# A change to a kernel

A Trainium2 kernel in raw Bass. Each change is traced through the code before it is run; then its result is given, and at the end why.

## The inputs

From the reference program:

~~~python
kernel_name = 'mk_gnn_preln_d2_gnn_r8_868b84'
~~~

The reference program's inputs, by name, type and shape:

~~~text
x: float32 [10000, 64]
src: int32 [160000]
dst: int32 [160000]
edge_attr_64: float32 [160000, 64]
L0_gnn_encW: float32 [64, 64]
L0_gnn_encb: float32 [64]
L0_gnn_eencW: float32 [64, 64]
L0_gnn_eencb: float32 [64]
L0_gnn_convW1: float32 [4, 64, 128]
L0_gnn_convb1: float32 [4, 128]
L0_gnn_convLnG: float32 [4, 128]
L0_gnn_convLnB: float32 [4, 128]
L0_gnn_convW2: float32 [4, 128, 64]
L0_gnn_convb2: float32 [4, 64]
L0_gnn_t: float32 [4]
L0_gnn_normG: float32 [4, 64]
L0_gnn_normB: float32 [4, 64]
L0_gnn_linW: float32 [64, 64]
L0_gnn_linb: float32 [64]
L1_gnn_WQ: float32 [64, 64]
L1_gnn_bQ: float32 [64]
L1_gnn_WK: float32 [64, 64]
L1_gnn_bK: float32 [64]
L1_gnn_WE: float32 [64, 64]
L1_gnn_bE: float32 [64]
L1_gnn_WV: float32 [64, 64]
L1_gnn_bV: float32 [64]
~~~

## The kernel

This version passes the check below. Parts that the changes do not touch are left out, as marked.

~~~python
from contextlib import ExitStack
import concourse.bass as bass
from concourse import mybir
N, E, D = 10000, 160000, 64
L, H = 4, 8
P = 128
EP = E // P
T = 25
NCH = EP // T
NPAIR = NCH // 2
NP = 125
NJ = N // NP
G = 4
NG = NJ // G
NGP = NG // 2
W = T + 1
WM = T + 2
HB = 128
HR = -(-N // HB)
BIG = 1.0e30
EPS, LN_EPS = 1e-7, 1e-5
C = 2
GATH = 16 * T
NGATH = 16 * G
INV_SQRT_HD = (D // H) ** -0.5
F32, I32, BF16 = mybir.dt.float32, mybir.dt.int32, mybir.dt.bfloat16
ALU, ACT, AX = mybir.AluOpType, mybir.ActivationFunctionType, mybir.AxisListType
def gnn_kernel(nc, a, out):
    ctx = ExitStack()
    with ctx:
        def sb(name, shape, dt=F32):
            return ctx.enter_context(nc.sbuf_tensor(name, shape, dt))
        def sem(name):
            return ctx.enter_context(nc.semaphore(name))
        def dram(name, shape, dt=F32):
            return nc.dram_tensor(name, shape, dt, kind="Internal").ap()
        def flat(t):
            return t[:, :, :].rearrange("p a b -> p (a b)")
        def groups(t, c):
            return t.rearrange("p (g c) -> p g c", c=c)
# ... lines 41 to 56 left out
        x_res = x_all[0:NP, :]
# ... lines 58 to 60 left out
        zeros = sb("zeros", [P, T * D // 4])
        eew = sb("eew", [D + 1, D])
        wew = sb("wew", [D + 1, D])
        encw = sb("encw", [D + 1, D])
# ... lines 65 to 69 left out
        b2 = sb("b2", [NP, L * D])
# ... lines 71 to 79 left out
        idx = [sb(f"idx{s}", [P, T], I32) for s in range(2)]
# ... lines 81 to 87 left out
        wbuf = sb("wbuf", [P, D, T])
        ebuf = sb("ebuf", [P, D, W])
# ... lines 90 to 92 left out
        nscan = sb("nscan", [P, D, W])
# ... lines 94 to 99 left out
        qs = [flat(r)[:, T * D:2 * T * D].rearrange("p (t c) -> p t c", c=D) for r in rows]
# ... lines 101 to 118 left out
        xnew = [groups(flat(rows[s])[0:NP, G * D:2 * G * D], D) for s in range(2)]
        kvq = [groups(flat(rows[s])[0:NP, 2 * G * D:5 * G * D], 3 * D) for s in range(2)]
        recd = groups(flat(zbuf)[0:NP, 0:G * D], D)
        h0 = groups(flat(zbuf)[0:NP, G * D:2 * G * D], D)
        h0T = sb("h0T", [D + 1, G * P])
        sqb = groups(flat(mbuf[0])[0:NP, 0:2 * G * D], 2 * D)
        hn = groups(flat(mbuf[1])[0:NP, 0:2 * G * D], 2 * D)
        hrT = flat(wbuf)[:, 0:G * P]
        lnx = groups(flat(dscan)[0:NP, 0:G * D], D)
        lnsq = groups(flat(dscan)[0:NP, G * D:2 * G * D], D)
        ss, std, rstd = (sb(n, [NP, G]) for n in ("ss", "std", "rstd"))
        mu, ss2, std2, rstd2 = (sb(n, [NP, G]) for n in ("mu", "ss2", "std2", "rstd2"))
        PS = ctx.enter_context(nc.psum_tensor("PS", [P, 4096], F32))
        ea = [PS[:, s * 2048:s * 2048 + T * D].rearrange("p (t c) -> p t c", c=D) for s in range(2)]
        psT = PS[0:D, 0:G * P].rearrange("p (g c) -> p g c", c=P)
        psH = PS[0:NP, 1024:1024 + G * 2 * D].rearrange("p (g c) -> p g c", c=2 * D)
        psN = PS[:, 2048:2048 + G * P].rearrange("p (g c) -> p g c", c=P)
        psX = PS[0:NP, 3072:3072 + G * D].rearrange("p (g c) -> p g c", c=D)
        psK = PS[0:NP, 1024:1024 + G * 256].rearrange("p (g c) -> p g c", c=256)
        psA, psB = PS[:, 3712:3840], PS[:, 3840:3968]
        psA2, psB2 = PS[:, 1664:1792], PS[:, 1792:1920]
        psHist, psOff, psOrd = PS[0:HR, 1664:1792], PS[0:NP, 1792:1793], PS[0:1, 1793:1794]
        dst_i = flat(wbuf)[:, 0:EP].bitcast(I32)
        dst_f = flat(mbuf[0])[:, 0:EP]
        ne_f = flat(mbuf[1])[:, 0:EP]
        tmp_i = flat(nscan)[:, 0:EP].bitcast(I32)
        iota_i = flat(smax)[:, 0:HB].bitcast(I32)
        pcol_i = flat(smax)[:, HB:HB + 1].bitcast(I32)
        dprev = flat(smax)[:, HB + 1:HB + 2].bitcast(I32)
        col = [flat(smax)[:, HB + 2 + n:HB + 3 + n] for n in range(6)]
        wbc = flat(smax)[:, 2 * HB:3 * HB]
        nrow = flat(smax)[0:1, 3 * HB:3 * HB + 2 * D]
        used = [0]
        def part(floats):
            used[0] += floats
            return x_all[:, used[0] - floats:used[0]]
# ... lines 155 to 162 left out
        row_f, same, after = (flat(lbuf)[:, n * P:(n + 1) * P] for n in (2, 3, 4))
# ... lines 164 to 181 left out
        xtab_v = xtab.rearrange("(p j) c -> p j c", p=NP)
# ... lines 183 to 186 left out
        qst_v = qstart.rearrange("(p e) c -> p (e c)", p=P)
        qst_t = qstart.rearrange("(p e) c -> p e c", p=P)
        cnt_v = cnttab.rearrange("a b -> (a b)")[0:N].rearrange("(p j) -> p j", p=NP)
        x3 = x_res.rearrange("p (j c) -> p j c", c=D)
        w_in, x_in, dst_in = sem("w_in"), sem("x_in"), sem("dst_in")
        pool_pro, dve_pro = sem("pool_pro"), sem("dve_pro")
        qzero, const_out, cnt_out, cnt_in = (sem(n) for n in "qzero const_out cnt_out cnt_in".split())
# ... lines 194 to 201 left out
        idx_in = [sem(f"idx_in{s}") for s in range(2)]
        gathered = [sem(f"gathered{s}") for s in range(2)]
        stored = [sem(f"stored{s}") for s in range(2)]
        ea_done, z_done, m_done, l_done, flag_done = (sem(n) for n in "ea_done z_done m_done l_done flag_done".split())
        s_done, w_done, hadd_done, hred_done, hmax_done, cs_done = (
            sem(n) for n in "s_done w_done hadd_done hred_done hmax_done cs_done".split())
        er_done, fr_done, e_done, f_done = (sem(n) for n in "er_done fr_done e_done f_done".split())
        me_done, d_done, n_done, cd_done, cn_done, rows_done = (
            sem(n) for n in "me_done d_done n_done cd_done cn_done rows_done".split())
        reset_done, bias_done = sem("reset_done"), sem("bias_done")
        tail_done, br_pe, br_dve, br_act = (sem(n) for n in "tail_done br_pe br_dve br_act".split())
        head_in, head_out = sem("head_in"), sem("head_out")
        nd_in = [sem(f"nd_in{s}") for s in range(2)]
        xold_in = [sem(f"xold_in{s}") for s in range(2)]
        xnew_out = [sem(f"xnew_out{s}") for s in range(2)]
        rec_done, agg_done, h0_done, h0T_done, h0c_done, hw1_done, sq_done, ss_done, std_done, rstd_done = (
# ... lines 218 to 222 left out
        p_ln, p_std, p_h, p_hT, p_hc, p_x, p_new = (
            sem(n) for n in "p_ln p_std p_h p_hT p_hc p_x p_new".split())
        p_out = [sem(f"p_out{s}") for s in range(2)]
# ... lines 226 to 231 left out
        qs_in = [sem(f"qs_in{s}") for s in range(2)]
        ms_out = [sem(f"ms_out{s}") for s in range(2)]
        keep_done, qv_done, qsc_done, qc_done, kq_done, sr_done, c1_done, c2_done, ex_done, msg_done, ssc_done, sc_done, ro_done = (
            sem(n) for n in ("keep_done qv_done qsc_done qc_done kq_done sr_done c1_done c2_done ex_done msg_done "
                             "ssc_done sc_done ro_done").split())
# ... lines 237 to 241 left out
        LNK = 7
        TILES = E // P
        SOK = 9
        BRK = 13
        NW = 20
        block = ctx.enter_context(nc.Block())
        held = {e: sem(f"held_{e}") for e in ("sp", "pool", "act", "pe", "dve")}
        def hold(eng, name):
            eng.sem_inc(held[name], 1)
        @block.sync
        def _(sp):
            sp.dma_start(dst_i, dst_v).then_inc(dst_in, 16)
            sp.wait_ge(dve_pro, 1)
            sp.dma_start(dprev[1:P, :], dst_v[0:P - 1, EP - 1:EP], allow_slow_non_contiguous=True).then_inc(dst_in, 16)
# ... lines 256 to 282 left out
            with sp.If(flag > 0):
                sp.dma_start(place_v, zeros[0:NP, 0:NJ].bitcast(I32)).then_inc(so_tab, 16)
                sp.wait_ge(so_tab, 16)
                for moves in (False, True):
                    with sp.Fori(0, TILES // 2) as i:
                        sp.wait_ge(so_free, i * 2 + (TILES + 1 if moves else 1))
                        hold(sp, "sp")
                        two = bass.ds(i * 2, 2)
                        sp.dma_start(edge[:, :, D + 1].bitcast(I32), node_t[:, two], allow_slow_non_contiguous=True).then_inc(so_in, 16)
                        sp.dma_start(row_i.rearrange("p k n -> p (k n)"), a["dst"][bass.ds(i * (2 * P), 2 * P)].partition_broadcast(P)).then_inc(so_in, 16)
                        if moves:
                            sp.dma_start(edge[:, :, D].bitcast(I32), src_t[:, two], allow_slow_non_contiguous=True).then_inc(so_in, 16)
                            sp.dma_start(edge[:, :, 0:D], attr_t[:, two, :]).then_inc(so_in, 16)
                    if not moves:
# ... lines 297 to 302 left out
                with sp.Fori(0, NCH) as c:
                    sp.dma_start(sorted_rows, edges_v[:, bass.ds(c * T, T), :]).then_inc(so_rows, 16)
                    sp.wait_ge(so_copied, c + 1)
                    sp.dma_start(attrT_s[:, c, :], attr[0][0:D, :]).then_inc(so_out, 16)
                    sp.dma_start(src_s[:, bass.ds(c * T, T)], idx[0][:, :]).then_inc(so_out, 16)
                    sp.dma_start(dst_s[:, bass.ds(c * T, T)], idx[1][:, :]).then_inc(so_out, 16)
                    sp.wait_ge(so_out, c * 48 + 48)
                    hold(sp, "sp")
                sp.dma_start(dst_i, dst_s).then_inc(so_back, 16)
                sp.dma_start(dprev[1:P, :], dst_s[0:P - 1, EP - 1:EP], allow_slow_non_contiguous=True).then_inc(so_back, 16)
            with sp.Fori(0, NGP) as i:
                for s in range(2):
                    q = sp.snap(i * 2 + s)
                    sp.wait_ge(p_new, q + 1 + C)
                    sp.dma_start(xtab_v[:, bass.ds(q * G, G), :], xnew[s]).then_inc(p_out[s], 16)
            def load_chunk(c, g, u, s):
                for came, attrs, srcs in ((flag < 1, attrT, src_v), (flag > 0, attrT_s, src_s)):
                    with sp.If(came):
                        sp.wait_ge(ea_done, g + 1)
                        sp.dma_start(attr[s][0:D, :], attrs[:, c, :]).then_inc(attr_in[s], 16)
                        sp.wait_ge(z_done, g + 1)
                        sp.dma_start(idx[s][:, :], srcs[:, bass.ds(c * T, T)]).then_inc(idx_in[s], 16)
            def load_group(layer, j, s):
                sp.wait_ge(h0_done, layer * NG + (j * 2 + s + 1))
                sp.dma_start(xold[s], xtab_v[:, bass.ds((j * 2 + s) * G, G), :]).then_inc(xold_in[s], 16)
            def store_group(layer, j, s):
                sp.wait_ge(xnew_done, layer * NG + j * 2 + s + 1)
                sp.dma_start(xtab_v[:, bass.ds((j * 2 + s) * G, G), :], xnew[s]).then_inc(xnew_out[s], 16)
            with sp.Fori(0, L) as layer:
                with sp.Fori(0, NPAIR) as i:
                    for s in range(2):
                        c = sp.snap(i * 2 + s)
                        load_chunk(c, sp.snap(layer * NCH + c), sp.snap(layer * NPAIR + i), s)
                        with sp.If(layer < 1):
                            sp.dma_start(qst_v[:, bass.ds(c * (T * D), T * D)].rearrange("p (n f) -> p n f", n=4),
                                         zeros[:, :].unsqueeze(1).to_broadcast([P, 4, T * D // 4])).then_inc(qzero, 16)
                with sp.If(layer < 1):
                    sp.wait_ge(counted, NCH + C)
                    sp.dma_start(cnttab, counts[:, :]).then_inc(cnt_out, 16)
                    sp.wait_ge(cnt_out, 16)
                    sp.dma_start(cnt, cnt_v).then_inc(cnt_in, 16)
                for s in range(2):
                    sp.wait_ge(stored[s], layer * (16 * NPAIR) + 16 * (NPAIR + 1))
                for j in range(4):
                    load_group(layer, j // 2, j % 2)
                with sp.Fori(2, NGP) as j:
                    for s in range(2):
                        load_group(layer, j, s)
# ... lines 351 to 353 left out
            def load_x(q, s):
                sp.wait_ge(q_x1, q + 1)
                hold(sp, "sp")
                sp.dma_start(xold[s], xtab_v[:, bass.ds(q * G, G), :]).then_inc(q_in[s], 16)
                sp.dma_start(xnew[s], x_v[:, bass.ds(q * G, G), :]).then_inc(q_in[s], 16)
            for s in range(2):
                sp.wait_ge(xnew_out[s], 16 * (L * NGP + 1))
            for q in range(2):
                load_x(q, q)
            with sp.Fori(0, NGP - 1) as i:
                for s in range(2):
                    q = sp.snap(i * 2 + s)
                    load_x(q + 2, s)
            for s in range(2):
                sp.wait_ge(q_sc[s], NGP * NGATH)
                sp.wait_ge(q_out[s], NGP * 32 + 32)
            with sp.Fori(0, NPAIR) as i:
                for s in range(2):
                    c = sp.snap(i * 2 + s)
                    load_chunk(c, sp.snap(c + L * NCH), sp.snap(i + L * NPAIR), s)
                    sp.wait_ge(qv_done, c + 1)
                    sp.dma_start(qs[s], qst_t[:, bass.ds(c * T, T), :]).then_inc(qs_in[s], 16)
            for s in range(2):
                sp.wait_ge(ms_out[s], 16 * (NPAIR + 1))
            with sp.Fori(0, NGP) as j:
                for s in range(2):
                    sp.wait_ge(o_done, j * 2 + s + 1 + C)
                    sp.dma_start(out_v[:, bass.ds((j * 2 + s) * G, G), :], xnew[s]).then_inc(o_out[s], 16)
            for s in range(2):
                sp.wait_ge(o_out[s], 16 * (NGP + 1))
        @block.gpsimd
        def _(pool):
# ... lines 386 to 388 left out
            pool.iota(iota_i, pattern=[[1, HB]], base=0, channel_multiplier=0).then_inc(pool_pro, 1)
            pool.iota(pcol_i, pattern=[[0, 1]], base=EP - 1, channel_multiplier=EP).then_inc(pool_pro, 1)
            pool.wait_ge(pool_pro, 4)
            pool.affine_select(out=ident[:, :], in_=ident[:, :], compare_op=ALU.not_equal, fill=1.0, base=0,
# ... lines 393 to 416 left out
            for s in range(2):
                pool.wait_ge(p_out[s], 16 * (NGP + 1))
            with pool.Fori(0, L) as layer:
                with pool.Fori(0, NPAIR) as i:
# ... lines 421 to 459 left out
            for s in range(2):
                pool.wait_ge(q_out[s], NGP * 32 + 32)
            pool.indirect_dma_start(qhead[:, :], None, qtab,
                                    bass.IndirectOffsetOnAxis(ap=dsthead[:, :], axis=0)).then_inc(qhead_in, 16)
            with pool.Fori(0, NPAIR) as i:
                for s in range(2):
                    pool.wait_ge(idx_in[s], i * 16 + (16 + 16 * L * NPAIR))
                    pool.wait_ge(msg_done, i * 2 + s + 1)
                    hold(pool, "pool")
                    for k in range(T):
                        pool.indirect_dma_start(kvg[s][:, k, :], None, kvtab,
                                                bass.IndirectOffsetOnAxis(ap=idx[s][:, k:k + 1], axis=0)).then_inc(gathered[s], 16)
            for s in range(2):
                pool.wait_ge(ms_out[s], 16 * (NPAIR + 1))
            pool.indirect_dma_start(headnd[:, 0:D], None, msrows,
                                    bass.IndirectOffsetOnAxis(ap=hidx[:, :], axis=0)).then_inc(mhead_in, 16)
# ... lines 476 to 485 left out
        def _(act):
# ... lines 487 to 489 left out
                act.sem_inc(stored[s], 16)
                act.sem_inc(ms_out[s], 16)
            act.sem_inc(p_new, C)
            def root(q):
                act.wait_ge(p_ln, q * LNK + 5)
                act.activation(std2[:, :], ss2[:, :], ACT.Sqrt, bias=epscol[0:NP, :], scale=1.0 / D).then_inc(p_std, 1)
            def encoded(q, u, s, following):
                act.wait_ge(p_hT, q + 1 + C)
                act.activation(h0T[0:D, :].rearrange("p (g c) -> p g c", c=P)[:, :, 0:NP], psT[:, :, 0:NP], ACT.Copy).then_inc(p_hc, 1)
                if following:
                    root(q + 1)
                act.wait_ge(p_x, q + 1)
                act.wait_ge(p_out[s], u * 16 + 16)
                hold(act, "act")
                act.activation(xnew[s], psX, ACT.Copy).then_inc(p_new, 1)
            root(0)
            with act.Fori(0, NGP - 1) as i:
                for s in range(2):
                    encoded(act.snap(i * 2 + s), i, s, True)
            for s in range(2):
                encoded(NG - 2 + s, NGP - 1, s, s == 0)
            def flags_and_logits(c, g, s, layer):
                act.wait_ge(s_done, g + C)
                act.activation(flagx[:, :, 1:T + 1],
                               start_f[:, bass.ds(c * T + 1, T)].unsqueeze(1).to_broadcast([P, D, T]),
                               ACT.Copy, scale=-BIG).then_inc(flag_done, 1)
                act.wait_ge(m_done, g + 1 + C)
                act.wait_ge(cs_done, g + C)
                hold(act, "act")
                act.activation(lbuf[:, :, 1:T + 1], mbuf[s][:, :, :], ACT.Copy, scale=tcol[:, bass.ds(layer, 1)]).then_inc(l_done, 1)
            def exponentials(g):
                act.wait_ge(w_done, g + 1 + C)
                act.wait_ge(cn_done, g + C)
                act.activation(ebuf[:, :, 1:W], wbuf[:, :, :], ACT.Relu, scale=-1.0).then_inc(er_done, 1)
                act.activation(fbuf[:, :, 1:W], wbuf[:, :, :], ACT.Relu).then_inc(fr_done, 1)
                act.wait_ge(er_done, g + 1 + C)
                act.activation(ebuf[:, :, 1:W], ebuf[:, :, 1:W], ACT.Exp, scale=-1.0).then_inc(e_done, 1)
                act.wait_ge(fr_done, g + 1 + C)
                act.activation(fbuf[:, :, 1:W], fbuf[:, :, 1:W], ACT.Exp, scale=-1.0).then_inc(f_done, 1)
            def store_rows(c, g, u, s):
                act.wait_ge(n_done, g + 1 + C)
                act.wait_ge(stored[s], u * 16 + 16)
                act.activation(rows[s][:, :, 0:D].rearrange("p t c -> p c t"), nscan[:, :, 1:W], ACT.Copy)
                act.activation(rows[s][:, :, D:2 * D].rearrange("p t c -> p c t"), dscan[:, :, 1:W], ACT.Copy).then_inc(rows_done, 1)
                act.wait_ge(rows_done, g + 1 + C)
                act.dma_start(nd_v[:, bass.ds(c * T, T), :], rows[s][:, :, :]).then_inc(stored[s], 16)
            with act.Fori(0, L) as layer:
                g0 = act.snap(layer * NCH)
                u0 = act.snap(layer * NPAIR)
                act.wait_ge(reset_done, layer + 1)
                flags_and_logits(0, g0, 0, layer)
                exponentials(g0)
# ... lines 542 to 557 left out
                def transposed(q):
                    act.wait_ge(h0T_done, q + 1)
                    act.activation(h0T[0:D, :].rearrange("p (g c) -> p g c", c=P)[:, :, 0:NP], psT[:, :, 0:NP], ACT.Copy).then_inc(h0c_done, 1)
                def squares(q):
                    act.wait_ge(hw1_done, q + 1)
                    act.activation(sqb, psH, ACT.Square).then_inc(sq_done, 1)
                    act.wait_ge(ss_done, q + 1)
                    act.activation(std[:, :], ss[:, :], ACT.Sqrt, bias=epscol[0:NP, :], scale=1.0 / (2 * D)).then_inc(std_done, 1)
                def normed():
                    for k in range(G):
                        ins = act.activation(hn[:, k, :], psH[:, k, :], ACT.Copy, scale=rstd[:, k:k + 1])
                    ins.then_inc(hn_done, 1)
                def hidden(q):
                    act.wait_ge(hnT_done, q + 1)
                    hold(act, "act")
                    act.activation(hrT.rearrange("p (g c) -> p g c", c=P)[:, :, 0:NP], psN[:, :, 0:NP], ACT.Relu,
                                   bias=lnb[:, bass.ds(layer, 1)], scale=lng[:, bass.ds(layer, 1)]).then_inc(hr_done, 1)
                def residual_squares(j, q):
                    act.wait_ge(xadd_done, q + 1 + C)
                    hold(act, "act")
                    act.activation(lnsq, x3[:, bass.ds(j * G, G), :], ACT.Square).then_inc(sq2_done, 1)
                def residual_std(q):
                    act.wait_ge(ss2_done, q + 1)
                    act.activation(std2[:, :], ss2[:, :], ACT.Sqrt, bias=epscol[0:NP, :], scale=1.0 / D).then_inc(std2_done, 1)
# ... lines 582 to 607 left out
            def x_T(q):
                act.wait_ge(q_hT, q + 1)
                act.activation(h0T[0:D, :].rearrange("p (g c) -> p g c", c=P)[:, :, 0:NP], psT[:, :, 0:NP], ACT.Copy).then_inc(q_hc, 1)
            def x1_std(q):
                act.wait_ge(q_ln, q * LNK + 5)
                act.activation(std2[:, :], ss2[:, :], ACT.Sqrt, bias=epscol[0:NP, :], scale=1.0 / D).then_inc(q_std, 1)
            def h_T(q):
                act.wait_ge(q_h2T, q + 1 + C)
                act.activation(hrT[0:D, :].rearrange("p (g c) -> p g c", c=P)[:, :, 0:NP], psT[:, :, 0:NP], ACT.Copy).then_inc(q_h2c, 1)
            def store_kvq(q, u, s):
                act.wait_ge(q_kvq, q + 1)
                act.wait_ge(q_out[s], u * 32 + 32)
                act.wait_ge(q_free, q + 1)
                hold(act, "act")
                act.activation(kvq[s], psK[:, :, 0:3 * D], ACT.Copy).then_inc(q_kc, 1)
                act.wait_ge(q_kc, q + 1 + C)
                act.dma_start(kvtab_v[:, bass.ds(q * G, G), :], kvq[s][:, :, 0:2 * D]).then_inc(q_out[s], 16)
                act.dma_start(qtab_v[:, bass.ds(q * G, G), :], kvq[s][:, :, 2 * D:3 * D]).then_inc(q_out[s], 16)
# ... lines 626 to 641 left out
            with act.Fori(0, NPAIR) as i:
                for s in range(2):
                    c = act.snap(i * 2 + s)
                    act.wait_ge(ssc_done, c + C)
                    act.activation(keepx[:, :, 1:W], start_f[:, bass.ds(c * T, T)].unsqueeze(1).to_broadcast([P, D, T]),
                                   ACT.Copy, bias=1.0, scale=-1.0).then_inc(keep_done, 1)
                    act.wait_ge(qs_in[s], i * 16 + 16)
                    act.wait_ge(qsc_done, c + C)
                    act.activation(ebuf[:, :, 1:W], qs[s].rearrange("p t c -> p c t"), ACT.Copy).then_inc(qv_done, 1)
                    act.wait_ge(c2_done, c + 1)
                    act.activation(score[:, :, :], score[:, :, :], ACT.Exp).then_inc(ex_done, 1)
                    act.wait_ge(ssc_done, c + 1 + C)
                    act.wait_ge(ms_out[s], i * 16 + 16)
                    act.activation(msout[s].rearrange("p t c -> p c t"), nscan[:, :, 1:W], ACT.Copy).then_inc(ro_done, 1)
                    act.wait_ge(ro_done, c + 1 + C)
                    act.dma_start(ms_v[:, bass.ds(c * T, T), :], msout[s]).then_inc(ms_out[s], 16)
        @block.tensor
        def _(pe):
            pe.sem_inc(ea_done, C)
            pe.sem_inc(p_hT, C)
            def transposes(out, rows_, last):
                hold(pe, "pe")
                for k in range(G):
                    ins = pe.transpose(out[:, k, 0:NP], rows_[:, k, :], ident[0:NP, 0:NP])
                ins.then_inc(last, 1)
            pe.wait_ge(dve_pro, 3)
            pe.matmul(psOrd, col[1], col[1], start=True, stop=True).then_inc(ordered, 1)
            pe.wait_ge(pool_pro, 6)
            pe.wait_ge(dve_pro, 4)
            flag = pe.value_load(unsorted[0:1, 0:1], min_val=0, max_val=P)
            with pe.If(flag > 0):
                pe.wait_ge(so_scan, 1)
                pe.matmul(psOff, tri[0:NP, 0:NP], place_f[:, NJ - 1:NJ], start=True, stop=True).then_inc(so_off, 1)
                with pe.Fori(0, NCH) as c:
                    pe.wait_ge(so_rows, c * 16 + 16)
                    hold(pe, "pe")
                    for k in range(T):
                        ins = pe.transpose(psS[:, k * P:(k + 1) * P], sorted_rows[:, k, 0:D], ident[:, :])
                    ins.then_inc(so_T, 1)
            pe.wait_ge(w_in, 16 * (NW + 5))
            with pe.Fori(0, NG) as q:
                pe.wait_ge(p_h, q + 1)
                transposes(psT, h0, p_hT)
                pe.wait_ge(p_hc, q + 1)
                pe.wait_ge(p_new, q + C)
                hold(pe, "pe")
                for k in range(G):
                    ins = pe.matmul(psX[:, k, :], h0T[:, k * P:k * P + NP], encw[:, :], start=True, stop=True)
                ins.then_inc(p_x, 1)
            pe.wait_ge(dve_pro, 5)
            pe.matmul(psA, wbc, ident[:, :], start=True, stop=True).then_inc(passT, 1)
            def edge_terms(g, u, s, weight):
                pe.wait_ge(attr_in[s], u * 16 + 16)
                pe.wait_ge(z_done, g + 1)
                for k in range(T):
                    ins = pe.matmul(ea[s][:, k, :], attr[s][:, k * P:(k + 1) * P], weight[:, :], start=True, stop=True)
                ins.then_inc(ea_done, 1)
            with pe.Fori(0, L) as layer:
# ... lines 700 to 712 left out
                with pe.If(layer < 1):
                    pe.wait_ge(tables, 1)
                    pe.matmul(psOff, tri[0:NP, 0:NP], cum[:, NJ - 1:NJ], start=True, stop=True).then_inc(offs, 1)
                pe.wait_ge(tail_done, layer + 1)
                pe.wait_ge(cn_done, layer * NCH + NCH + C)
                pe.transpose(psA, tailr[:, :, :].rearrange("p a c -> p (a c)"), ident[:, :])
                pe.transpose(psB, rows[1][:, T - 1, :], ident[:, :]).then_inc(br_pe, 1)
# ... lines 720 to 722 left out
                def sums_T(q):
                    pe.wait_ge(h0_done, q + 1 + C)
                    transposes(psT, h0, h0T_done)
                def times_w1(q):
                    pe.wait_ge(h0c_done, q + 1)
                    for k in range(G):
                        ins = pe.matmul(psH[:, k, :], h0T[:, k * P:k * P + NP], w1[:, bass.ds(layer * (2 * D), 2 * D)], start=True, stop=True)
                    ins.then_inc(hw1_done, 1)
                def hidden_T(q):
                    pe.wait_ge(hn_done, q + 1)
                    transposes(psN, hn, hnT_done)
                def times_w2(q):
                    pe.wait_ge(hr_done, q + 1)
                    pe.wait_ge(xadd_done, q + C)
                    hold(pe, "pe")
                    for k in range(G):
                        ins = pe.matmul(psX[:, k, :], hrT[:, k * P:k * P + NP], w2[:, bass.ds(layer * D, D)], start=True, stop=True)
                    ins.then_inc(hw2_done, 1)
# ... lines 741 to 757 left out
            def x_T(u, s):
                pe.wait_ge(q_in[s], u * 32 + 32)
                transposes(psT, xold[s], q_hT)
            def times_lin(q):
                pe.wait_ge(q_hc, q + 1)
                pe.wait_ge(q_x1, q + C)
                hold(pe, "pe")
                for k in range(G):
                    ins = pe.matmul(psX[:, k, :], h0T[:, k * P:k * P + NP], linw[:, :], start=True, stop=True)
                ins.then_inc(q_lin, 1)
            def h_T(q):
                pe.wait_ge(q_h, q + 1)
                transposes(psT, h0, q_h2T)
            def times_kvq(q):
                pe.wait_ge(q_h2c, q + 1)
                pe.wait_ge(q_kc, q + C)
                hold(pe, "pe")
                for k in range(G):
                    ins = pe.matmul(psK[:, k, 0:3 * D], hrT[0:D + 1, k * P:k * P + NP], kvqw[:, :], start=True, stop=True)
                ins.then_inc(q_kvq, 1)
# ... lines 778 to 795 left out
            with pe.Fori(0, NPAIR) as i:
                for s in range(2):
                    edge_terms(pe.snap(i * 2 + (s + L * NCH)), pe.snap(i + L * NPAIR), s, wew)
            pe.wait_ge(ro_done, NCH + C)
            pe.transpose(psA[0:D, :], msout[1][:, T - 1, :], ident[:, :]).then_inc(b_pe, 1)
            pe.wait_ge(b_dve, 1)
            pe.transpose(psB2[:, 0:D], xsc[0:D, 0:P], ident[0:D, 0:D]).then_inc(b_pe, 1)
        @block.vector
        def _(v):
# ... lines 805 to 813 left out
            def link(ins):
                count[0] += 1
                ins.then_inc(chain, 1)
                v.wait_ge(chain, count[0])
            def signal(ins):
                count[1] += 1
                ins.then_inc(dve_pro, 1)
                v.wait_ge(dve_pro, count[1])
            signal(v.memset(dprev, -1))
            v.memset(zeros[:, :], 0.0)
            v.memset(nrow[:, 0:D], 0.0)
            signal(v.memset(nrow[:, D:2 * D], 1.0))
            v.memset(h0T[D:D + 1, :], 1.0)
            v.memset(rsc[:, 0:1], -BIG)
            v.memset(xsc[:, 0:1], 0.0)
            link(v.memset(epscol[:, :], LN_EPS))
            v.wait_ge(dst_in, 32)
            link(v.tensor_copy(dst_f, dst_i))
            link(v.tensor_copy(col[0], dprev))
# ... lines 833 to 847 left out
                            def place_step(ins):
                                step[0] += 1
                                ins.then_inc(so_steps, 1)
                                v.wait_ge(so_steps, n * SOK + step[0])
                                hold(v, "dve")
# ... lines 853 to 945 left out
            def one_hots(c):
                v.tensor_tensor(oh_hi, hi_b[:, bass.ds(c * T, T)].unsqueeze(2).to_broadcast([P, T, HR]),
                                iota_b[:, 0:HR].unsqueeze(1).to_broadcast([P, T, HR]), ALU.is_equal)
                v.tensor_tensor(oh_lo, lo_b[:, bass.ds(c * T, T)].unsqueeze(2).to_broadcast([P, T, HB]),
                                iota_b.unsqueeze(1).to_broadcast([P, T, HB]), ALU.is_equal).then_inc(onehots, 1)
            def add_counts(c):
                v.wait_ge(counted, c + C)
                v.wait_ge(hist, c + 1)
                v.tensor_tensor(counts[:, :], counts[:, :], psHist, ALU.add).then_inc(counted, 1)
# ... lines 955 to 964 left out
            for s in range(2):
                v.wait_ge(p_out[s], 16 * (NGP + 1))
            v.memset(lbuf[:, :, T + 1:WM], -BIG)
            v.memset(flagx[:, :, 0:1], 0.0)
            v.memset(flagx[:, :, T + 1:WM], -BIG)
            link(v.memset(fbuf[:, :, 0:1], 0.0))
            def node_tables():
                steps = [0]
                def table(ins):
                    steps[0] += 1
                    ins.then_inc(tables, 1)
                    v.wait_ge(tables, steps[0])
                v.wait_ge(cnt_in, 16)
                table(v.tensor_tensor_scan(cum, cnt, cnt, 0.0, ALU.add, ALU.max))
                v.tensor_scalar(has, cnt, 0.0, None, ALU.is_gt)
                v.wait_ge(offs, 1)
                table(v.tensor_copy(off, psOff))
                table(v.tensor_scalar(cum, cum, off, None, ALU.add))
                table(v.tensor_tensor(spos, cum, cnt, ALU.subtract))
                for pos, before in ((epos, 1.0), (spos, 0.0)):
                    table(v.tensor_scalar(pos, cum if before else spos, -before - E, None, ALU.add))
                    table(v.tensor_tensor(pos, pos, has, ALU.mult))
                    table(v.tensor_scalar(pos, pos, float(E), None, ALU.add))
                v.tensor_copy(endix[:, :], epos)
                table(v.tensor_copy(startix[:, :], spos))
                table(v.memset(x_res, 0.0))
            def message(c, g, u, s):
                v.wait_ge(gathered[s], u * GATH + GATH)
                v.wait_ge(ea_done, g + 1 + C)
                v.wait_ge(cs_done, g + C)
                v.tensor_tensor(zbuf[:, :, :], ea[s].rearrange("p t c -> p c t"), xg[s].rearrange("p t c -> p c t"),
                                ALU.add).then_inc(z_done, 1)
                v.wait_ge(z_done, g + 1 + C)
                v.tensor_scalar(mbuf[s][:, :, :], zbuf[:, :, :], 0.0, EPS, ALU.max, ALU.add).then_inc(m_done, 1)
            def maximum(c, g, s):
                v.wait_ge(l_done, g + 1 + C)
                v.wait_ge(cs_done, g + C)
                v.tensor_tensor_scan(flat(smax), flat(lbuf), flat(flagx), -BIG, ALU.max, ALU.add).then_inc(s_done, 1)
                v.wait_ge(s_done, g + 1 + C)
                v.wait_ge(f_done, g + C)
                v.tensor_tensor(wbuf[:, :, :], lbuf[:, :, 1:T + 1], smax[:, :, 0:T], ALU.subtract).then_inc(w_done, 1)
                v.tensor_tensor(zbuf[:, :, :], lbuf[:, :, 1:T + 1],
                                headneg[:, bass.ds(c * T, T)].unsqueeze(1).to_broadcast([P, D, T]), ALU.add).then_inc(hadd_done, 1)
                v.wait_ge(hadd_done, g + 1)
                v.tensor_reduce(headr2[:, :], zbuf[:, :, :], AX.X, ALU.max).then_inc(hred_done, 1)
                v.wait_ge(hred_done, g + 1)
                v.tensor_tensor(headr[:, :], headr[:, :], headr2[:, :], ALU.max).then_inc(hmax_done, 1)
                v.wait_ge(hmax_done, g + 1)
                v.tensor_copy(lbuf[:, :, 0], smax[:, :, T]).then_inc(cs_done, 1)
            def sums(g, s):
                v.wait_ge(f_done, g + 1 + C)
                v.wait_ge(cn_done, g + C)
                v.tensor_tensor(mebuf[:, :, 1:W], mbuf[s][:, :, :], ebuf[:, :, 1:W], ALU.mult).then_inc(me_done, 1)
                v.wait_ge(rows_done, g + C)
                v.tensor_tensor_scan(flat(dscan), flat(fbuf), flat(ebuf), 0.0, ALU.mult, ALU.add).then_inc(d_done, 1)
                v.wait_ge(me_done, g + 1 + C)
                v.tensor_tensor_scan(flat(nscan), flat(fbuf), flat(mebuf), 0.0, ALU.mult, ALU.add).then_inc(n_done, 1)
                v.wait_ge(d_done, g + 1 + C)
                v.tensor_copy(ebuf[:, :, 0], dscan[:, :, T]).then_inc(cd_done, 1)
                v.wait_ge(n_done, g + 1 + C)
                v.tensor_copy(mebuf[:, :, 0], nscan[:, :, T]).then_inc(cn_done, 1)
            with v.Fori(0, L) as layer:
                g0 = v.snap(layer * NCH)
# ... lines 1028 to 1030 left out
                v.memset(mebuf[:, :, 0:1], 0.0)
                v.memset(headr[:, :], -BIG).then_inc(reset_done, 1)
                v.wait_ge(reset_done, layer + 1)
                message(0, g0, u0, 0)
                maximum(0, g0, 0)
# ... lines 1036 to 1040 left out
                        with v.If(layer < 1):
                            one_hots(c + 2)
                        sums(g, s)
                        maximum(c + 1, g + 1, 1 - s)
                        with v.If(layer < 1):
                            add_counts(c + 2)
                with v.If(layer < 1):
                    node_tables()
                v.tensor_tensor(x3, x3, b2[:, bass.ds(layer * D, D)].unsqueeze(1).to_broadcast([NP, NJ, D]), ALU.add).then_inc(bias_done, 1)
                sums(g0 + (NCH - 2), 0)
                message(NCH - 1, g0 + (NCH - 1), u0 + (NPAIR - 1), 1)
                maximum(NCH - 1, g0 + (NCH - 1), 1)
                sums(g0 + (NCH - 1), 1)
                step = [0]
                def bridge(ins):
                    step[0] += 1
                    ins.then_inc(br_dve, 1)
                    v.wait_ge(br_dve, layer * BRK + step[0])
# ... lines 1059 to 1081 left out
                def reciprocals(u, s):
                    v.wait_ge(nd_in[s], u * NGATH + NGATH)
                    v.reciprocal(recd, nd[s][:, :, D:2 * D]).then_inc(rec_done, 1)
                def aggregates(q, u, s):
                    v.wait_ge(rec_done, q + 1)
                    v.tensor_tensor(recd, recd, nd[s][:, :, 0:D], ALU.mult).then_inc(agg_done, 1)
                    v.wait_ge(agg_done, q + 1)
                    v.wait_ge(xold_in[s], u * 16 + 16)
                    v.tensor_tensor(h0, recd, xold[s], ALU.add).then_inc(h0_done, 1)
                def deviation(q):
                    v.wait_ge(sq_done, q + 1)
                    v.tensor_reduce(ss[:, :], sqb, AX.X, ALU.add).then_inc(ss_done, 1)
                    v.wait_ge(std_done, q + 1)
                    v.reciprocal(rstd[:, :], std[:, :]).then_inc(rstd_done, 1)
                def residual(j, q):
                    grp = bass.ds(j * G, G)
                    v.wait_ge(hw2_done, q + 1)
                    hold(v, "dve")
                    v.tensor_tensor(x3[:, grp, :], x3[:, grp, :], psX, ALU.add).then_inc(xadd_done, 1)
# ... lines 1101 to 1211 left out
def kernel(x, src, dst, edge_attr_64, **w):
# ... lines 1213 to 1216 left out
    ins = {"x": x, "src": src, "dst": dst,
           "attr": edge_attr_64, "attrT": np.asarray(edge_attr_64).reshape(P, EP, D).transpose(2, 1, 0).reshape(D, E),
           "convLnG_T": w["L0_gnn_convLnG"].T, "convLnB_T": w["L0_gnn_convLnB"].T}
    for n in ("encW", "encb", "eencW", "eencb", "convW1", "convb1", "convW2", "convb2", "t", "normG", "normB", "linW", "linb"):
        ins[n] = w["L0_gnn_" + n]
    for n in ("WQ", "bQ", "WK", "bK", "WE", "bE", "WV", "bV"):
        ins[n] = w["L1_gnn_" + n]
    nc = bacc.Bacc("TRN2", target_bir_lowering=False, num_devices=1)
    arrays, aps = {}, {}
    for n, v in ins.items():
        v = np.ascontiguousarray(v)
        arrays["in_" + n] = v
        aps[n] = nc.dram_tensor("in_" + n, v.shape, mybir.dt.from_np(v.dtype), kind="ExternalInput").ap()
    out = nc.dram_tensor("out", (N, D), F32, kind="ExternalOutput").ap()
# ... lines 1231 to 1234 left out
~~~

## The check

Each version is built for the chip and then run in the instruction-level simulator with its race detector on. The run must end, and the outputs must be finite and agree with the reference within bounds. A version can fail by a data race, a semaphore race, a deadlock, NaN or inf, wrong values, a read of memory that it has not written, or a refusal by the build. The simulator fills memory that was never written with NaN and refuses most reads of bytes that still belong to an earlier tile.

## Change 1, to the kernel above

~~~diff
--- before.py
+++ after.py
@@ -10,7 +10,7 @@
 NPAIR = NCH // 2
 NP = 125
 NJ = N // NP
-G = 4
+G = 8
 NG = NJ // G
 NGP = NG // 2
 W = T + 1
@@ -124,6 +124,7 @@
         sqb = groups(flat(mbuf[0])[0:NP, 0:2 * G * D], 2 * D)
         hn = groups(flat(mbuf[1])[0:NP, 0:2 * G * D], 2 * D)
         hrT = flat(wbuf)[:, 0:G * P]
+        hT = [h0T[:, :], hrT[0:D + 1, :]]
         lnx = groups(flat(dscan)[0:NP, 0:G * D], D)
         lnsq = groups(flat(dscan)[0:NP, G * D:2 * G * D], D)
         ss, std, rstd = (sb(n, [NP, G]) for n in ("ss", "std", "rstd"))
@@ -138,10 +139,10 @@
         psA, psB = PS[:, 3712:3840], PS[:, 3840:3968]
         psA2, psB2 = PS[:, 1664:1792], PS[:, 1792:1920]
         psHist, psOff, psOrd = PS[0:HR, 1664:1792], PS[0:NP, 1792:1793], PS[0:1, 1793:1794]
-        dst_i = flat(wbuf)[:, 0:EP].bitcast(I32)
+        dst_i = flat(nscan)[:, 0:EP].bitcast(I32)
         dst_f = flat(mbuf[0])[:, 0:EP]
         ne_f = flat(mbuf[1])[:, 0:EP]
-        tmp_i = flat(nscan)[:, 0:EP].bitcast(I32)
+        tmp_i = flat(ebuf)[:, 0:EP].bitcast(I32)
         iota_i = flat(smax)[:, 0:HB].bitcast(I32)
         pcol_i = flat(smax)[:, HB:HB + 1].bitcast(I32)
         dprev = flat(smax)[:, HB + 1:HB + 2].bitcast(I32)
@@ -208,7 +209,7 @@
         er_done, fr_done, e_done, f_done = (sem(n) for n in "er_done fr_done e_done f_done".split())
         me_done, d_done, n_done, cd_done, cn_done, rows_done = (
             sem(n) for n in "me_done d_done n_done cd_done cn_done rows_done".split())
-        reset_done, bias_done = sem("reset_done"), sem("bias_done")
+        reset_done = sem("reset_done")
         tail_done, br_pe, br_dve, br_act = (sem(n) for n in "tail_done br_pe br_dve br_act".split())
         head_in, head_out = sem("head_in"), sem("head_out")
         nd_in = [sem(f"nd_in{s}") for s in range(2)]
@@ -310,37 +311,45 @@
                     hold(sp, "sp")
                 sp.dma_start(dst_i, dst_s).then_inc(so_back, 16)
                 sp.dma_start(dprev[1:P, :], dst_s[0:P - 1, EP - 1:EP], allow_slow_non_contiguous=True).then_inc(so_back, 16)
-            with sp.Fori(0, NGP) as i:
-                for s in range(2):
-                    q = sp.snap(i * 2 + s)
-                    sp.wait_ge(p_new, q + 1 + C)
-                    sp.dma_start(xtab_v[:, bass.ds(q * G, G), :], xnew[s]).then_inc(p_out[s], 16)
-            def load_chunk(c, g, u, s):
+            def load_chunk(c, g, s):
                 for came, attrs, srcs in ((flag < 1, attrT, src_v), (flag > 0, attrT_s, src_s)):
                     with sp.If(came):
+                        sp.wait_ge(z_done, g + 1)
+                        sp.dma_start(idx[s][:, :], srcs[:, bass.ds(c * T, T)]).then_inc(idx_in[s], 16)
                         sp.wait_ge(ea_done, g + 1)
                         sp.dma_start(attr[s][0:D, :], attrs[:, c, :]).then_inc(attr_in[s], 16)
-                        sp.wait_ge(z_done, g + 1)
-                        sp.dma_start(idx[s][:, :], srcs[:, bass.ds(c * T, T)]).then_inc(idx_in[s], 16)
+            def zero_rows(c):
+                sp.dma_start(qst_v[:, bass.ds(c * (T * D), T * D)].rearrange("p (n f) -> p n f", n=4),
+                             zeros[:, :].unsqueeze(1).to_broadcast([P, 4, T * D // 4])).then_inc(qzero, 16)
             def load_group(layer, j, s):
                 sp.wait_ge(h0_done, layer * NG + (j * 2 + s + 1))
                 sp.dma_start(xold[s], xtab_v[:, bass.ds((j * 2 + s) * G, G), :]).then_inc(xold_in[s], 16)
             def store_group(layer, j, s):
                 sp.wait_ge(xnew_done, layer * NG + j * 2 + s + 1)
                 sp.dma_start(xtab_v[:, bass.ds((j * 2 + s) * G, G), :], xnew[s]).then_inc(xnew_out[s], 16)
+            for s in range(2):
+                load_chunk(s, s, s)
+            with sp.Fori(0, NGP) as i:
+                for s in range(2):
+                    q = sp.snap(i * 2 + s)
+                    sp.wait_ge(p_new, q + 1 + C)
+                    sp.dma_start(xtab_v[:, bass.ds(q * G, G), :], xnew[s]).then_inc(p_out[s], 16)
+            for c in range(2):
+                zero_rows(c)
             with sp.Fori(0, L) as layer:
-                with sp.Fori(0, NPAIR) as i:
+                with sp.Fori(1, NPAIR) as i:
                     for s in range(2):
                         c = sp.snap(i * 2 + s)
-                        load_chunk(c, sp.snap(layer * NCH + c), sp.snap(layer * NPAIR + i), s)
+                        load_chunk(c, sp.snap(layer * NCH + c), s)
                         with sp.If(layer < 1):
-                            sp.dma_start(qst_v[:, bass.ds(c * (T * D), T * D)].rearrange("p (n f) -> p n f", n=4),
-                                         zeros[:, :].unsqueeze(1).to_broadcast([P, 4, T * D // 4])).then_inc(qzero, 16)
+                            zero_rows(c)
                 with sp.If(layer < 1):
                     sp.wait_ge(counted, NCH + C)
                     sp.dma_start(cnttab, counts[:, :]).then_inc(cnt_out, 16)
                     sp.wait_ge(cnt_out, 16)
                     sp.dma_start(cnt, cnt_v).then_inc(cnt_in, 16)
+                for s in range(2):
+                    load_chunk(s, sp.snap(layer * NCH + (NCH + s)), s)
                 for s in range(2):
                     sp.wait_ge(stored[s], layer * (16 * NPAIR) + 16 * (NPAIR + 1))
                 for j in range(4):
@@ -367,12 +376,17 @@
             for s in range(2):
                 sp.wait_ge(q_sc[s], NGP * NGATH)
                 sp.wait_ge(q_out[s], NGP * 32 + 32)
-            with sp.Fori(0, NPAIR) as i:
+            def load_q(c, s):
+                sp.wait_ge(qv_done, c + 1)
+                hold(sp, "sp")
+                sp.dma_start(qs[s], qst_t[:, bass.ds(c * T, T), :]).then_inc(qs_in[s], 16)
+            for s in range(2):
+                load_q(s, s)
+            with sp.Fori(1, NPAIR) as i:
                 for s in range(2):
                     c = sp.snap(i * 2 + s)
-                    load_chunk(c, sp.snap(c + L * NCH), sp.snap(i + L * NPAIR), s)
-                    sp.wait_ge(qv_done, c + 1)
-                    sp.dma_start(qs[s], qst_t[:, bass.ds(c * T, T), :]).then_inc(qs_in[s], 16)
+                    load_chunk(c, sp.snap(c + L * NCH), s)
+                    load_q(c, s)
             for s in range(2):
                 sp.wait_ge(ms_out[s], 16 * (NPAIR + 1))
             with sp.Fori(0, NGP) as j:
@@ -493,21 +507,26 @@
             def root(q):
                 act.wait_ge(p_ln, q * LNK + 5)
                 act.activation(std2[:, :], ss2[:, :], ACT.Sqrt, bias=epscol[0:NP, :], scale=1.0 / D).then_inc(p_std, 1)
-            def encoded(q, u, s, following):
+            def turned(q, s):
                 act.wait_ge(p_hT, q + 1 + C)
-                act.activation(h0T[0:D, :].rearrange("p (g c) -> p g c", c=P)[:, :, 0:NP], psT[:, :, 0:NP], ACT.Copy).then_inc(p_hc, 1)
-                if following:
-                    root(q + 1)
+                act.activation(hT[s].rearrange("p (g c) -> p g c", c=P)[0:D, :, 0:NP], psT[:, :, 0:NP], ACT.Copy).then_inc(p_hc, 1)
+            def encoded(q, u, s):
                 act.wait_ge(p_x, q + 1)
                 act.wait_ge(p_out[s], u * 16 + 16)
                 hold(act, "act")
                 act.activation(xnew[s], psX, ACT.Copy).then_inc(p_new, 1)
             root(0)
+            turned(0, 0)
+            root(1)
             with act.Fori(0, NGP - 1) as i:
                 for s in range(2):
-                    encoded(act.snap(i * 2 + s), i, s, True)
-            for s in range(2):
-                encoded(NG - 2 + s, NGP - 1, s, s == 0)
+                    q = act.snap(i * 2 + s)
+                    turned(q + 1, 1 - s)
+                    encoded(q, i, s)
+                    root(q + 2)
+            turned(NG - 1, 1)
+            for s in range(2):
+                encoded(NG - 2 + s, NGP - 1, s)
             def flags_and_logits(c, g, s, layer):
                 act.wait_ge(s_done, g + C)
                 act.activation(flagx[:, :, 1:T + 1],
@@ -679,15 +698,28 @@
                         ins = pe.transpose(psS[:, k * P:(k + 1) * P], sorted_rows[:, k, 0:D], ident[:, :])
                     ins.then_inc(so_T, 1)
             pe.wait_ge(w_in, 16 * (NW + 5))
-            with pe.Fori(0, NG) as q:
+            def input_T(q):
                 pe.wait_ge(p_h, q + 1)
                 transposes(psT, h0, p_hT)
-                pe.wait_ge(p_hc, q + 1)
+            def times_enc(q, s):
                 pe.wait_ge(p_new, q + C)
                 hold(pe, "pe")
                 for k in range(G):
-                    ins = pe.matmul(psX[:, k, :], h0T[:, k * P:k * P + NP], encw[:, :], start=True, stop=True)
+                    ins = pe.matmul(psX[:, k, :], hT[s][:, k * P:k * P + NP], encw[:, :], start=True, stop=True)
                 ins.then_inc(p_x, 1)
+            input_T(0)
+            with pe.Fori(0, NGP - 1) as i:
+                for s in range(2):
+                    q = pe.snap(i * 2 + s)
+                    pe.wait_ge(p_hc, q + 1)
+                    hold(pe, "pe")
+                    input_T(q + 1)
+                    times_enc(q, s)
+            pe.wait_ge(p_hc, NG - 1)
+            input_T(NG - 1)
+            times_enc(NG - 2, 0)
+            pe.wait_ge(p_hc, NG)
+            times_enc(NG - 1, 1)
             pe.wait_ge(dve_pro, 5)
             pe.matmul(psA, wbc, ident[:, :], start=True, stop=True).then_inc(passT, 1)
             def edge_terms(g, u, s, weight):
@@ -823,7 +855,8 @@
             v.memset(zeros[:, :], 0.0)
             v.memset(nrow[:, 0:D], 0.0)
             signal(v.memset(nrow[:, D:2 * D], 1.0))
-            v.memset(h0T[D:D + 1, :], 1.0)
+            for s in range(2):
+                v.memset(hT[s][D:D + 1, :], 1.0)
             v.memset(rsc[:, 0:1], -BIG)
             v.memset(xsc[:, 0:1], 0.0)
             link(v.memset(epscol[:, :], LN_EPS))
@@ -987,7 +1020,7 @@
                     table(v.tensor_scalar(pos, pos, float(E), None, ALU.add))
                 v.tensor_copy(endix[:, :], epos)
                 table(v.tensor_copy(startix[:, :], spos))
-                table(v.memset(x_res, 0.0))
+                table(v.tensor_copy(x3, b2[:, 0:D].unsqueeze(1).to_broadcast([NP, NJ, D])))
             def message(c, g, u, s):
                 v.wait_ge(gathered[s], u * GATH + GATH)
                 v.wait_ge(ea_done, g + 1 + C)
@@ -1044,10 +1077,11 @@
                         maximum(c + 1, g + 1, 1 - s)
                         with v.If(layer < 1):
                             add_counts(c + 2)
+                with v.If(layer > 0):
+                    v.tensor_tensor(x3, x3, b2[:, bass.ds(layer * D, D)].unsqueeze(1).to_broadcast([NP, NJ, D]), ALU.add)
+                sums(g0 + (NCH - 2), 0)
                 with v.If(layer < 1):
                     node_tables()
-                v.tensor_tensor(x3, x3, b2[:, bass.ds(layer * D, D)].unsqueeze(1).to_broadcast([NP, NJ, D]), ALU.add).then_inc(bias_done, 1)
-                sums(g0 + (NCH - 2), 0)
                 message(NCH - 1, g0 + (NCH - 1), u0 + (NPAIR - 1), 1)
                 maximum(NCH - 1, g0 + (NCH - 1), 1)
                 sums(g0 + (NCH - 1), 1)
~~~

### Trace

1. Hunks in order.
- G 4→8: NG = 10, NGP = 5, NGATH = 128; every G-sized view doubles.
- `hT` pairs `h0T` with `hrT[0:D + 1]`, which lies in wbuf.
- `dst_i` moves from wbuf to nscan, and `tmp_i` from nscan to ebuf.
- `bias_done` is removed.
- SP: `load_chunk` loads idx before attr. Chunks 0 and 1 load before the input encoder, and the next phase's pair loads at the end of each layer. `zero_rows` and `load_q` are split out.
- ACT and PE: the encoder is software-pipelined over `hT[s]`.
- DVE: ones rows for both hT, x3 seeded from b2, and `node_tables` after `sums(NCH-2)`.

2. PSUM ranges at G = 8 (512 floats per bank).
- psT 0:1024 is banks 0-1, psH 1024:2048 banks 2-3, psN 2048:3072 banks 4-5, psX 3072:3584 exactly bank 6, and psK 1024:3072 banks 2-5.
- Each matmul stays in one bank: 192 columns at a stride of 256, 128 at 128, 64 at 64. psA at 3712 is clear of psX.
- The sizes close. The overlaps with `ea` are ea[0] = 0:1600 and ea[1] = 2048:3648.

3. SBUF views.
- xnew takes floats 512:1024 of rows and kvq 1024:2560, inside 3200. sqb and hn use 1024 of 1600, hrT 1024 of 1600, and recd plus h0 1024 of 1600.
- kvq now crosses qs (1600:3200). Does `load_q` overwrite kvq before its store ends? SP first runs `sp.wait_ge(q_out[s], NGP * 32 + 32)`, which closes it.
- h0T grows by 2 KiB per partition. The sizes of many buffers are left out, so no total can be formed.

4. Ones row of `hT[1]`.
- `v.memset(hT[s][D:D + 1, :], 1.0)` writes wbuf partition 64, columns 0:1024. The old dst_i there would have collided with it, but dst_i is now nscan (1250 of 1664 floats).
- PE passes `dve_pro` 4 before the encoder; the memset precedes the link on that queue. ACT writes partitions 0:64 only.
- Whether the sort's left-out views touch wbuf is not shown.

5. Encoder pipeline, first trips.
- ACT runs root(0), turned(0,0), root(1). PE runs input_T(0), waits p_hc ≥ 1, then input_T(1) and times_enc(0,0) with p_new ≥ 2, met by C.
- ACT's turned(1,1) needs p_hT ≥ 2+2, given by input_T(1). encoded(0) needs p_x ≥ 1, then root(2) follows.
- At q = 1, turned(2,0) rewrites hT[0]. ACT passed p_x ≥ 1 in encoded(0), so times_enc(0) has finished.
- psT is rewritten only after p_hc ≥ q+1, and psX only after p_new ≥ q+C.

6. Encoder tail.
- The loop ends at q = 7 with turned(8,0), encoded(7), root(9). Then come turned(9,1), encoded(8), encoded(9).
- PE waits p_hc ≥ 9, then runs input_T(9), times_enc(8,0), a wait for p_hc ≥ 10, and times_enc(9,1). There is no cycle among the printed waits.

7. Load counts.
- Before layer l, idx_in[s] has l·NPAIR + 1 loads: one in the prologue, NPAIR−1 in each loop and one at each layer end. Attention's first wait, 16 + 16·L·NPAIR, matches.
- The z_done and ea_done thresholds g+1 with C = 2 still mean chunk g−2. Overwriting of idx and attr closes.

8. `node_tables` placement and x3.
- SP issues cnt_out and cnt_in before the new layer-end loads, so `v.wait_ge(cnt_in, 16)` can be met while chunk NCH−1 is pending.
- The final x3 copy comes after epos and spos are read into endix and startix, and its `table` waits. For layer > 0 the bias add is followed on the same queue by waited operations before residual. No printed line waits on bias_done.

9. What else did the old position of the attr load order? `edge_terms` waits only for `attr_in[s]` and `z_done`, then writes ea[s]. Formerly SP issued layer 0's attr load after its loop `sp.wait_ge(p_new, q + 1 + C)` for every q. Thus attr_in also proved that ACT's last `act.activation(xnew[s], psX, ACT.Copy)` had finished reading bank 6.
- Now `load_chunk(s, s, s)` precedes that loop, and z_done ≥ 2 is the seeded start by the C convention. After times_enc(9,1), PE runs passT and may go to chunk 1, whose ea[1] covers psX. ACT may still be waiting on p_out before its copy.
- No printed line orders the pair. PE lines 700-712 are left out and could hold a wait.

10. The same question at a layer boundary.
- The last `v.tensor_tensor(x3[:, grp, :], x3[:, grp, :], psX, ALU.add)` reads bank 6. The old next-layer loads sat behind SP's stores, whose helper waits xnew_done (the final store lines are left out).
- The new loads precede `load_group`, so attr_in is met long before. For g = NCH+1, z_done needs only the previous layer's last chunk. PE's own `xadd_done` wait before times_w2 covers group q−1, not the last group.

11. The same question entering attention.
- times_kvq(9) fills psK at 1024:3072, and ACT reads it in `act.activation(kvq[s], psK[:, :, 0:3 * D], ACT.Copy)`. ea[0] at 0:1600 overwrites 1024:1600, and ea[1] from 2048 overwrites more.
- The old load followed SP's wait for q_out, issued by ACT after q_kc, so attr_in carried the order. Now attr_in for that chunk arrives in layer 3, and z_done for g = L·NCH dates from that layer.
- `edge_terms` therefore orders nothing against the last copy. Lines 778-795 are left out; no added line supplies a q_kc wait.
- The Trainium skill's PSUM page says two engines on the same bank and quadrant are not arbitrated but raise a collision, so queue order on PE alone is no protection.

12. Weighing. The pipelined encoder, counters and aliases close on the printed lines. Three places lost an order formerly carried by attr_in: psX after the encoder, psX at layer ends, and psK before attention. A left-out PE wait could close each, but all three would have to be present already. The forecast is a PSUM data race, first met where chunk 1's edge terms enter bank 6 after the encoder, or otherwise at a later boundary.

Verdict before the run: it fails with a data race (chance of passing: 36 in 100).

### Result

The version failed with a data race.

~~~text
PsumBankConflict: PSUM bank conflict (core 0): PE WRITE(PS) and the earlier Activation READ(PS) both use PSUM bank 6, partitions 0-31, and nothing orders them: the earlier instruction is Activation instruction #30 and engine PE is only synchronized with Activation instructions through #29.
Prior Instruction I-2154 : ACT Activation out=[dt.float32@rows1_set+512:[[3200, 125], [1, 512]]] in=[dt.float32@PS_set+3072:[[4096, 125], [1, 512]], 0, 1, 0] func=ActivationFunctionType.Copy  update:S[p_new]++1
Current Instruction I-2915 :  PE Matmult out=[dt.float32@PS_set+3072:[[4096, 128], [1, 64]]] in=[dt.float32@eew_set:[[64, 65], [1, 64]], dt.float32@attr1_set+2048:[[3200, 65], [1, 128]]] start_tensor_calc=True stop_tensor_calc=True tile_size=(128, 128) tile_position=(0, 0) 
  F
~~~

## Trying a fix

Step 9 found this fault: `S[p_new]` marks the ACT read of psX in bank 6, and `attr1_set` with `eew_set` marks the PE write as ea[1]. PE needs a final `p_new` wait. Steps 10 and 11 need the same for `xadd_done` and `q_kc`.

~~~diff
--- before.py
+++ after.py
@@ -721,4 +721,5 @@
             pe.wait_ge(p_hc, NG)
             times_enc(NG - 1, 1)
+            pe.wait_ge(p_new, NG + C)
             pe.wait_ge(dve_pro, 5)
             pe.matmul(psA, wbc, ident[:, :], start=True, stop=True).then_inc(passT, 1)
@@ -730,4 +731,5 @@
                 ins.then_inc(ea_done, 1)
             with pe.Fori(0, L) as layer:
+                pe.wait_ge(xadd_done, layer * NG + C)
                 with pe.Fori(0, NPAIR) as i:
                     for s in range(2):
@@ -825,4 +827,5 @@
             h_T(NG - 1)
             times_kvq(NG - 1)
+            pe.wait_ge(q_kc, NG + C)
             pe.wait_ge(q_kc, NG + C)
             with pe.Fori(0, NPAIR) as i:
~~~

The three waits put PE behind the last psX copy, each layer's last residual read and the last psK copy. With the C seeds the counts are 12, `layer * 10 + 2` and 12. None of those reads needs later PE work, so no deadlock is expected. The main risk is another order that the early loads removed in left-out lines, such as a gather of `xtab` or an alias of attr or idx. Chance of passing: 77 in 100.

The patched version passed the check.

The run confirms that the three waits together pass the check; the patched version was not run on a chip. The `p_new` wait cures the reported fault and keeps the early loads. "Steps 10 and 11 need the same" guessed at left-out lines: the message shows only the encoder pair, and no run tested the `xadd_done` and `q_kc` waits alone. The patch's own context lines show that `pe.wait_ge(q_kc, NG + C)` already stood before the attention loop. The added copy of that line therefore orders nothing new, and the claim that step 11's place needed the wait was false. The `xadd_done` wait may be more order than needed. PE gives up edge terms beside the last encoder copy.

## Why change 1 failed

The deciding rule comes from the message: two engines on one PSUM bank and quadrant need an order. Before the change, layer 0's attr loads stood behind SP's wait on `p_new` for every q, so PE's wait on `attr_in[s]` carried it. A chip would be exposed too (not run): the Trainium skill's PSUM page says such overlap is not arbitrated and colliding reads mostly return wrong data. The code also overwrites the bytes being copied.

The trace in hindsight. The forecast was right, and step 9 decided it. Its open doubt, a wait in the left-out PE lines, is settled: none ordered this pair. Step 11 was false in its conclusion: a left-out PE line, seen as context in the patch, already waits for `q_kc` to reach `NG + C` before the attention edge terms, so the last copy out of psK stayed ordered. Step 12 was false in counting that place among three lost orders. Step 10 names a further place, after `residual`. The failing run stopped before that place, and the patched version adds a wait there, so the runs do not show whether left-out lines already order it; that step rested on unseen code. The pass settles nothing about the chip.

To carry over. When a DMA load is hoisted above a wait, check which other engines used that load's semaphore as indirect proof of the wait, above all for PSUM views that share a bank, and give the consumer its own wait where no other order remains.
